# A change to a kernel

A Trainium2 kernel in Tile. Each change is traced through the code before it is run; then its result is given, and at the end why.

## The kernel

This version passes the check below.

~~~python
import heapq
from contextlib import ExitStack
import numpy as np
import concourse.bass as bass
import concourse.tile as tile
from concourse import bass_utils, mybir
F32 = mybir.dt.float32
F16 = mybir.dt.float16
BF = mybir.dt.bfloat16
I32 = mybir.dt.int32
U32 = mybir.dt.uint32
AF = mybir.ActivationFunctionType
ALU = mybir.AluOpType
AX = mybir.AxisListType
PSUM = bass.MemoryType.PSUM
DRAM = bass.MemoryType.DRAM
P = 128
NB = 8
D = 256
MAGIC = 12599808.0
RND = 12582912.0
OFF = {"q": 0, "k": 256, "v": 512, "g": 1024, "gk": 1536}
WID = {"q": 256, "k": 256, "v": 512, "g": 512, "gk": 16}
CW = 1552
NT = 39
CAP = 2048 + P
NROW = 8 * CAP + P
ROW = 264
WE = 3072
CST = [("idf", P), ("tri", P), ("up", P + 1), ("ltrif", P), ("rev", 8), ("ecap", 8), ("jj", NT), ("cj", NT), ("idsf", 16), ("trash", P)]
NCST = sum(k for _, k in CST)
GROUPS = 1, 2, 2, 2, 1
TAGS_A = {
    "A": (3, "ps_ws ptg py pt pt2 pz pd pq pv_ pg pa pax po pto pyo ph0 ph1 pyf"),
    "C": (2, "xT pq2 psc ptr pk ptc cT pout x2T pl pr pvv"),
    "D": (2, "psk"),
    "E": (1, "po2"),
}
TAGS_B = {
    "T": (1, "pcnt pt3x"),
    "H": (4, "phr ph0 ph1 pyf"),
    "G": (1, "pgr"),
    "Y": (2, "pyr"),
}
class Ctx:
    def psum(self, name, dt=F32):
        tag = self.tag[name]
        return self.ps.tile([P, 512 if dt == F32 else 1024], dt, tag=tag, name="p_" + name, bufs=self.pb[tag])
def bc(ap, shape):
    return ap.to_broadcast(shape)
def rsqrt(K, out, v, scale, eps, tag):
    nc = K.nc
    t = K.sm.tile([P, v.shape[1]], F32, tag="rq" + tag, name="rsq")
    nc.scalar.activation(t, v, AF.Ln, scale=scale, bias=K.eps[eps])
    nc.scalar.activation(out, t, AF.Exp, scale=-0.5)
OPT = {"lnl1": "a", "lnl2": "a", "xq0": "a", "xq1": "a", "xg": "a", "oq": "a", "kx": "a", "aX": "a", "gs": "v", "qhi": "a", "qlo": "v", "xThi": "a", "cThi": "a", "x2hi": "v", "x2T": "v", "quant0": "v", "quant1": "v", "quant2": "p", "quant3": "p", "v2": "v", "cu": "a", "x2lo": "p", "oqn": "p", "thg": "p", "g": "p"}
def affine(K, e, out, x, scale, bias):
    nc = K.nc
    if e == "a":
        f = AF.Copy if isinstance(bias, float) else AF.Identity
        nc.scalar.activation(out, x, f, scale=scale, bias=bias)
    else:
        (nc.vector if e == "v" else nc.gpsimd).tensor_scalar(out, x, scale, bias, ALU.mult, ALU.add)
def evac(K, e, out, x, bias=0.0):
    nc = K.nc
    if e == "a":
        nc.scalar.activation(out, x, AF.Copy, bias=bias) if bias else nc.scalar.copy(out, x)
    elif bias:
        nc.vector.tensor_scalar(out, x, bias, None, ALU.add)
    else:
        nc.vector.tensor_copy(out, x)
def eng(K, e):
    return {"v": K.nc.vector, "p": K.nc.gpsimd}[e]
def consts(K, A):
    nc, cp = K.nc, K.cp
    c = cp.tile([P, NCST], F32, name="cst")
    nc.scalar.dma_start(c, A["cst"])
    o = 0
    for n, k in CST:
        setattr(K, n, c[:, o : o + k])
        o += k
    K.idh = cp.tile([P, P], F16, name="idh")
    nc.vector.tensor_copy(K.idh, K.idf)
    K.ones = cp.tile([P, P], F32, name="ones")
    nc.gpsimd.memset(K.ones, 1.0)
    ep = cp.tile([P, 2], F32, name="ep")
    K.eps = {}
    for i, v in enumerate((1e-8, 1e-5)):
        nc.gpsimd.memset(ep[:, i : i + 1], v)
        K.eps[v] = ep[:, i : i + 1]
def s1_weights(K, A):
    nc = K.nc
    wp = K.s1w
    K.tern = wp.tile([P, 2, CW], F16, name="tern")
    K.two = wp.tile([P, 4, D], F16, name="two")
    K.tgk2 = wp.tile([16, D], F16, name="tgk2")
    K.n5 = wp.tile([P, 5, D], F32, name="n5")
    nc.scalar.dma_start(K.n5, A["n5"].partition_broadcast(P))
    lp = K.ld
    wall = lp.tile([P, 2, CW], F32, name="wall")
    nc.sync.dma_start(wall, A["wall"].rearrange("(k p) o -> p k o", p=P))
    wo = lp.tile([P, 4, D], F32, name="wo")
    nc.sync.dma_start(wo, A["wo"].rearrange("(k p) o -> p k o", p=P))
    wgk2 = lp.tile([16, D], F32, name="wgk2")
    nc.sync.dma_start(wgk2, A["wgk2"])
    K.ngk2 = wp.tile([P, 16], F32, name="ngk2")
    nc.sync.dma_start(K.ngk2, A["ngk2"].partition_broadcast(P))
    K.bgk2 = wp.tile([P, D], F32, name="bgk2")
    nc.sync.dma_start(K.bgk2, A["bgk2"].partition_broadcast(P))
    K.xb[1] = load_x(K, A, 1)
    K.no = wp.tile([P, 2 * D], F32, name="no")
    nc.sync.dma_start(K.no, A["no"].partition_broadcast(P))
    wsc = K.cp.tile([P, 7], F32, name="wsc")
    asum = lp.tile([P, 7], F32, name="asum")
    nc.gpsimd.memset(asum, 0.0)
    icnt = lp.tile([P, 7], F32, name="icnt")
    names = ["q", "k", "v", "g", "gk"]
    cnt = [65536, 65536, 131072, 131072, 4096, 4096, 131072]
    for i in range(7):
        nc.gpsimd.memset(icnt[:, i : i + 1], 1.0 / cnt[i])
    junk = lp.tile([P, 1024], BF, name="junk")
    for i, n in enumerate(names):
        w = WID[n]
        v = wall[:, :, OFF[n] : OFF[n] + w]
        if i in (2, 4):
            nc.vector.tensor_reduce(asum[:, i : i + 1], v, AX.XY, ALU.add, apply_absolute_value=True)
        else:
            nc.scalar.activation(junk[:, : 2 * w].rearrange("p (k o) -> p k o", k=2), v, AF.Abs, accum_out=asum[:, i : i + 1])
    nc.vector.tensor_reduce(asum[:16, 5:6], wgk2, AX.X, ALU.add, apply_absolute_value=True)
    nc.scalar.activation(junk.rearrange("p (k o) -> p k o", k=4), wo, AF.Abs, accum_out=asum[:, 6:7])
    ps = K.psum("ps_ws")
    nc.tensor.matmul(ps[:, :7], K.ones, asum, start=True, stop=True)
    nc.vector.tensor_tensor(wsc, ps[:, :7], icnt, ALU.mult)
    nc.vector.tensor_scalar(wsc, wsc, 1e-5, None, ALU.max)
    wr = lp.tile([P, 7], F32, name="wr")
    nc.vector.reciprocal(wr, wsc)
    K.cw = K.cp.tile([P, 7], F32, name="cw")
    nc.vector.tensor_scalar(K.cw, wsc, 512.0 / 127.0, None, ALU.mult)
    def ternary(out, src, sc, en):
        en.tensor_scalar(src, src, sc, RND, ALU.mult, ALU.add)
        nc.vector.tensor_scalar(out, src, -RND, -1.0, ALU.add, ALU.max)
        nc.vector.tensor_scalar(out, out, 1.0, None, ALU.min)
    for i in (4, 0, 1, 2, 3):
        n = names[i]
        w = WID[n]
        ternary(K.tern[:, :, OFF[n] : OFF[n] + w], wall[:, :, OFF[n] : OFF[n] + w], wr[:, i : i + 1],
                nc.vector if i in (4, 0, 1) else nc.gpsimd)
    ternary(K.tgk2, wgk2, wr[:16, 5:6], nc.vector)
    ternary(K.two, wo, wr[:, 6:7], nc.gpsimd)
def act_scales(K, am, rstd, tag):
    nc = K.nc
    _, n, m = am.shape
    mm = K.sm.tile([P, n, m], F32, tag=tag + "mm", name="mm")
    rb = bc(rstd.unsqueeze(2), [P, n, m])
    nc.vector.tensor_tensor(mm, am, rb, ALU.mult)
    nc.vector.tensor_scalar(mm, mm, 1e-5, None, ALU.max)
    s = K.sm.tile([P, n, m], F32, tag=tag + "s", name="s")
    nc.vector.reciprocal(s, mm)
    nc.vector.scalar_tensor_tensor(s, s, 127.0, rb, ALU.mult, ALU.mult)
    return s, mm
def layernorm(K, pre, out, tag):
    nc = K.nc
    st = K.sm.tile([P, 2, 6], F32, tag="lnst" + tag, name="lnst")
    mv = K.sm.tile([P, 2, 2], F32, tag="lnmv" + tag, name="lnmv")
    for c in range(2):
        nc.vector.bn_stats(st[:, c, :], pre[:, c, :])
        nc.vector.bn_aggr(mv[:, c, :], st[:, c, :])
    r = K.sm.tile([P, 2], F32, tag="lnr" + tag, name="lnr")
    rsqrt(K, r, mv[:, :, 1], 1.0, 1e-5, tag)
    nb = K.sm.tile([P, 2], F32, tag="lnb" + tag, name="lnb")
    nc.vector.scalar_tensor_tensor(nb, mv[:, :, 0], -1.0, r, ALU.mult, ALU.mult)
    for c in range(2):
        affine(K, OPT["ln" + tag], out[:, c, :], pre[:, c, :], r[:, c : c + 1], nb[:, c : c + 1])
def load_x(K, A, b):
    xb = K.s1.tile([P, 2, D], F32, tag="xb", name="xb", bufs=K.bf["xb"])
    K.nc.sync.dma_start(xb, A["x"][b * 256 : (b + 1) * 256, :].rearrange("(c p) d -> p c d", p=P))
    return xb
def stage1(K, A, b):
    nc, w, sm = K.nc, K.s1, K.sm
    xb = K.xb.pop(b) if b in K.xb else load_x(K, A, b)
    us = []
    am = sm.tile([P, 2, 5], F32, tag="am", name="am")
    ssq = sm.tile([P, 2], F32, tag="ssq", name="ssq")
    for c in range(2):
        junk = w.tile([P, D], BF, tag="junk", name="junk", bufs=1)
        nc.scalar.activation(junk, xb[:, c, :], AF.Square, accum_out=ssq[:, c : c + 1])
        u = w.tile([P, 5, D], F32, tag="u", name="u", bufs=K.bf["u"])
        nc.gpsimd.tensor_tensor(u, bc(xb[:, c : c + 1, :], [P, 5, D]), K.n5, ALU.mult)
        nc.vector.tensor_reduce(am[:, c, :], u, AX.X, ALU.max, apply_absolute_value=True)
        us.append(u)
    yield 9
    rstd = sm.tile([P, 2], F32, tag="rstd", name="rstd")
    rsqrt(K, rstd, ssq, 1.0 / D, 1e-8, "a")
    s, mm = act_scales(K, am, rstd, "m")
    dq = sm.tile([P, 2, 5], F32, tag="dq", name="dq", bufs=4)
    nc.vector.tensor_tensor(dq, mm, bc(K.cw[:, None, :5], [P, 2, 5]), ALU.mult)
    def quant(i, en, pt, o):
        for c in range(2):
            u = us[c][:, i, :]
            en.tensor_scalar(u, u, s[:, c, i : i + 1], MAGIC, ALU.mult, ALU.add)
            vh = u.bitcast(F16)[:, ::2]
            for k in range(2):
                nc.tensor.transpose(pt[:, o + k * 256 + c * P : o + k * 256 + (c + 1) * P], vh[:, k * P : (k + 1) * P], K.idh)
    pt = K.psum("ptg", F16)
    quant(4, nc.vector, pt, 0)
    xg = w.tile([P, 2, 256], F16, tag="xg", name="xg", bufs=1)
    evac(K, OPT["xg"], xg.rearrange("p k t -> p (k t)"), pt[:, :512], -3.0)
    yield 12
    py = K.psum("py")
    for c in range(2):
        for k in range(2):
            nc.tensor.matmul(py[:, c * 16 : c * 16 + 16], xg[:, k, c * P : (c + 1) * P], K.tern[:, k, OFF["gk"] :],
                             start=(k == 0), stop=(k == 1))
    S2 = [P, 2, 16]
    y1 = sm.tile(S2, F32, tag="y1", name="y1")
    nc.vector.tensor_tensor(y1, py[:, :32].rearrange("p (c r) -> p c r", c=2), bc(dq[:, :, 4:5], S2), ALU.mult)
    sq = sm.tile(S2, F32, tag="ysq", name="ysq")
    nc.vector.tensor_tensor(sq, y1, y1, ALU.mult)
    ms2 = sm.tile([P, 2], F32, tag="ms2", name="ms2")
    nc.vector.tensor_reduce(ms2, sq, AX.X, ALU.add)
    rs2 = sm.tile([P, 2], F32, tag="rs2", name="rs2")
    rsqrt(K, rs2, ms2, 1.0 / 16, 1e-8, "b")
    u2 = sm.tile(S2, F32, tag="yu2", name="yu2")
    nc.vector.tensor_tensor(u2, y1, bc(K.ngk2[:, None, :], S2), ALU.mult)
    am2 = sm.tile([P, 2, 1], F32, tag="pam2", name="pam2")
    nc.vector.tensor_reduce(am2, u2, AX.X, ALU.max, apply_absolute_value=True)
    s2, mm2 = act_scales(K, am2, rs2, "p2")
    dq2 = sm.tile([P, 2], F32, tag="pdq2", name="pdq2")
    nc.vector.tensor_scalar(dq2, mm2[:, :, 0], K.cw[:, 5:6], None, ALU.mult)
    nc.vector.tensor_tensor(u2, u2, bc(s2, S2), ALU.mult)
    nc.vector.tensor_scalar(u2, u2, MAGIC, None, ALU.add)
    yield 14
    skv = sm.tile([P, 2], F32, tag="skv", name="skv", bufs=4)
    nc.vector.tensor_tensor(skv, dq[:, :, 1], dq[:, :, 2], ALU.mult)
    so = sm.tile([P, 2], F32, tag="so", name="so", bufs=4)
    nc.vector.scalar_tensor_tensor(so, dq[:, :, 0], 0.125, dq[:, :, 3], ALU.mult, ALU.mult)
    ng = sm.tile([P, 2], F32, tag="ng", name="ng", bufs=4)
    nc.vector.tensor_scalar(ng, dq[:, :, 3], -1.0, None, ALU.mult)
    xq = w.tile([P, 4, 2, 256], F16, tag="xq", name="xq", bufs=K.bf["xq"])
    for i2 in range(2):
        pt = K.psum("pt", F16)
        quant(2 * i2, eng(K, OPT["quant%d" % (2 * i2)]), pt, 0)
        quant(2 * i2 + 1, eng(K, OPT["quant%d" % (2 * i2 + 1)]), pt, 512)
        evac(K, OPT["xq%d" % i2], xq[:, 2 * i2 : 2 * i2 + 2].rearrange("p a k t -> p (a k t)"), pt, -3.0)
    yield 16
    pt2 = K.psum("pt2", F16)
    for c in range(2):
        nc.tensor.transpose(pt2[:16, c * P : (c + 1) * P], u2[:, c, :].bitcast(F16)[:, ::2], K.idh)
    yq = w.tile([16, 256], F16, tag="yq", name="yq", bufs=1)
    nc.vector.tensor_scalar(yq, pt2[:16, :256], -3.0, None, ALU.add)
    pz = K.psum("pz")
    z = w.tile([P, 2, D], F32, tag="z", name="z", bufs=1)
    for c in range(2):
        nc.tensor.matmul(pz[:, c * D : (c + 1) * D], yq[:, c * P : (c + 1) * P], K.tgk2, start=True, stop=True)
        nc.vector.scalar_tensor_tensor(z[:, c, :], pz[:, c * D : (c + 1) * D], dq2[:, c : c + 1], K.bgk2, ALU.mult, ALU.add)
    e = w.tile([P, 2, D], F32, tag="ge", name="ge", bufs=1)
    nc.scalar.activation(e, z, AF.Abs)
    nc.scalar.activation(e, e, AF.Exp, scale=-1.0)
    nc.scalar.activation(e, e, AF.Ln, bias=1.0)
    nc.scalar.activation(z, z, AF.Relu, scale=-1.0)
    g = w.tile([P, 2, D], F32, tag="g", name="g", bufs=1)
    eng(K, OPT["g"]).tensor_tensor(g, z, e, ALU.add)
    yield 21
    eD = w.tile([P, 2, 257], F32, tag="eD", name="eD", bufs=1)
    eN = w.tile([P, 2, 256], F32, tag="eN", name="eN", bufs=1)
    for d in range(2):
        pd = K.psum("pd")
        nc.tensor.matmul(pd[:, 0:P], g[:, 0, d * P : (d + 1) * P], K.up[:, :P], start=True, stop=True)
        nc.tensor.matmul(pd[:, P : 2 * P + 1], g[:, 1, d * P : (d + 1) * P], K.up, start=True, stop=True)
        nc.scalar.activation(eD[:, d, :], pd[:, :257], AF.Exp)
        nc.scalar.activation(eN[:, d, :], pd[:, :256], AF.Exp, scale=-1.0)
    xf = sm.tile([P, 2], F32, tag="xf", name="xf")
    nc.vector.tensor_tensor(xf, eD[:, :, 127], eD[:, :, 256], ALU.mult)
    qt = w.tile([P, 2, 256], F32, tag="qt", name="qt", bufs=1)
    kt = w.tile([P, 2, 256], F32, tag="kt", name="kt", bufs=1)
    kx = w.tile([P, 2, P], F32, tag="kx", name="kx", bufs=1)
    for n, dst, ex, i in (("q", qt, eD, 0), ("k", kt, eN, 1)):
        pq = K.psum("pq")
        for d in range(2):
            for k in range(2):
                o = OFF[n] + d * P
                nc.tensor.matmul(pq[:, d * 256 : (d + 1) * 256], K.tern[:, k, o : o + P], xq[:, i, k, :], start=(k == 0), stop=(k == 1))
        nc.vector.tensor_tensor(dst, pq.rearrange("p (d t) -> p d t", d=2), ex[:, :, :256], ALU.mult)
    for d in range(2):
        affine(K, OPT["kx"], kx[:, d, :], kt[:, d, :P], xf[:, d : d + 1], 0.0)
    yield 25
    vs = w.tile([P, 2, 512], F32, tag="vs", name="vs", bufs=1)
    gg = []
    for c in range(2):
        pv = K.psum("pv_")
        for k in range(2):
            nc.tensor.matmul(pv, xq[:, 2, k, c * P : (c + 1) * P], K.tern[:, k, OFF["v"] : OFF["v"] + 512], start=(k == 0), stop=(k == 1))
        nc.scalar.activation(vs[:, c, :], pv, AF.Copy, scale=skv[:, c : c + 1])
        pg = K.psum("pg")
        for k in range(2):
            nc.tensor.matmul(pg, xq[:, 3, k, c * P : (c + 1) * P], K.tern[:, k, OFF["g"] : OFF["g"] + 512], start=(k == 0), stop=(k == 1))
        gs = w.tile([P, 512], F32, tag="gs", name="gs", bufs=2)
        evac(K, OPT["gs"], gs, pg)
        th = w.tile([P, 512], F32, tag="th", name="th", bufs=K.bf["th"])
        nc.scalar.activation(th, gs, AF.Exp, scale=ng[:, c : c + 1])
        nc.scalar.activation(th, th, AF.Ln, bias=1.0)
        nc.scalar.activation(th, th, AF.Exp, scale=-1.0)
        eng(K, OPT["thg"]).tensor_tensor(th, th, gs, ALU.mult)
        gg.append(th)
    yield 29
    triB = bc(K.tri[:, None, :], [P, 4, P])
    aD, aX = [], []
    for r in range(2):
        rs_ = slice(r * 64, r * 64 + 64)
        pa = K.psum("pa")
        for j in range(2):
            for c in range(2):
                cs = slice(c * P, (c + 1) * P)
                nc.tensor.matmul(pa[:, (2 * j + c) * P : (2 * j + c + 1) * P], kt[rs_, j, cs], qt[rs_, j, cs], start=True, stop=True)
        a = w.tile([P, 4, P], F32, tag=f"aD{r}", name="aD", bufs=1)
        nc.vector.tensor_tensor(a, pa.rearrange("p (h t) -> p h t", h=4), triB, ALU.mult)
        aD.append(a)
        pa = K.psum("pax")
        for j in range(2):
            nc.tensor.matmul(pa[:, j * P : (j + 1) * P], kx[rs_, j, :], qt[rs_, j, P:], start=True, stop=True)
        a = w.tile([P, 2, P], F32, tag=f"aX{r}", name="aX", bufs=1)
        evac(K, OPT["aX"], a, pa[:, : 2 * P].rearrange("p (h t) -> p h t", h=2))
        aX.append(a)
    yield 33
    am2 = sm.tile([P, 2, 1], F32, tag="am2", name="am2")
    ssq = sm.tile([P, 2], F32, tag="ssq2", name="ssq2")
    for c in range(2):
        po = K.psum("po")
        for h in range(4):
            hs = slice(h * P, (h + 1) * P)
            if c == 0:
                nc.tensor.matmul(po[:, hs], aD[h % 2][:, h // 2 * 2, :], vs[:, 0, hs], start=True, stop=True)
            else:
                nc.tensor.matmul(po[:, hs], aX[h % 2][:, h // 2, :], vs[:, 0, hs], start=True, stop=False)
                nc.tensor.matmul(po[:, hs], aD[h % 2][:, h // 2 * 2 + 1, :], vs[:, 1, hs], start=False, stop=True)
        o2 = gg[c]
        nc.vector.scalar_tensor_tensor(o2, po, so[:, c : c + 1], o2, ALU.mult, ALU.mult)
        junk = w.tile([P, 512], BF, tag="junk2", name="junk2", bufs=1)
        nc.scalar.activation(junk, o2, AF.Square, accum_out=ssq[:, c : c + 1])
        eng(K, OPT["oqn"]).tensor_tensor(o2, o2, K.no, ALU.mult)
        nc.vector.tensor_reduce(am2[:, c, :], o2, AX.X, ALU.max, apply_absolute_value=True)
    yield 40
    rs = sm.tile([P, 2], F32, tag="rs", name="rs")
    rsqrt(K, rs, ssq, 1.0 / 512, 1e-8, "c")
    s2, mm2 = act_scales(K, am2, rs, "o")
    dwo = sm.tile([P, 2], F32, tag="dwo", name="dwo")
    nc.vector.tensor_scalar(dwo, mm2[:, :, 0], K.cw[:, 6:7], None, ALU.mult)
    pt = K.psum("pto", F16)
    for c in range(2):
        v2 = gg[c]
        affine(K, OPT["v2"], v2, v2, s2[:, c, :], MAGIC)
        vh = v2.bitcast(F16)[:, ::2]
        for k in range(4):
            nc.tensor.transpose(pt[:, k * 256 + c * P : k * 256 + (c + 1) * P], vh[:, k * P : (k + 1) * P], K.idh)
    oq = w.tile([P, 4, 256], F16, tag="oq", name="oq", bufs=1)
    evac(K, OPT["oq"], oq.rearrange("p k t -> p (k t)"), pt, -3.0)
    yield 44
    py = K.psum("pyo")
    for c in range(2):
        for k in range(4):
            nc.tensor.matmul(py[:, c * D : (c + 1) * D], oq[:, k, c * P : (c + 1) * P], K.two[:, k, :], start=(k == 0), stop=(k == 3))
        nc.vector.scalar_tensor_tensor(xb[:, c, :], py[:, c * D : (c + 1) * D], dwo[:, c : c + 1], xb[:, c, :], ALU.mult, ALU.add)
    x1 = K.x1p.tile([P, 2, D], F32, tag="x1", name="x1", bufs=K.bf["x1"])
    layernorm(K, xb, x1, "l1")
    K.x1[b] = x1
    yield 49
def s2_prep(K, A):
    nc, cp = K.nc, K.s2c
    K.w4 = cp.tile([P, 2, 2, 4, D], F16, name="w4")
    K.bo = cp.tile([1, 2, D], F16, name="bo")
    K.bq = cp.tile([P, 2], F32, name="bq")
    nc.sync.dma_start(K.bq, A["bq"].rearrange("(c p) -> p c", p=P), allow_slow_non_contiguous=True)
    K.ra = cp.tile([P, 256], F32, name="ra")
    K.khl = K.dp.tile([2, D, NB * 77], F16, name="khl")
    K.vpd = K.dp.tile([NB, 77, 16, 32], F32, name="vpd")
    K.qst = [cp.tile([125, 16, 256], F16, name=f"qst{i}") for i in range(2)]
    K.kst = [cp.tile([125, 16, 77], F16, name=f"kst{i}") for i in range(2)]
    lp = K.ld
    if True:
        split_load(K, K.w4[:, 0].rearrange("p k q o -> p k (q o)"), K.w4[:, 1].rearrange("p k q o -> p k (q o)"), A["w4"].rearrange("(k p) o -> p k o", p=P))
        cx = lp.tile([P, 2, 2, NB * 77], F16, name="cx")
        split_load(K, cx[:, 0], cx[:, 1], A["ctxT"].rearrange("(k p) o -> p k o", p=P))
        yield 5
        bk = lp.tile([P, 2], F32, name="bk")
        nc.sync.dma_start(bk, A["bk"].rearrange("(c p) -> p c", p=P), allow_slow_non_contiguous=True)
        bv = lp.tile([77, D], F32, name="bv")
        nc.sync.dma_start(bv, A["bv"].partition_broadcast(77))
        bo = lp.tile([1, D], F32, name="bof")
        nc.sync.dma_start(bo, A["bo"].unsqueeze(0))
        nc.vector.tensor_copy(K.bo[:, 0], bo)
        nc.vector.tensor_tensor(K.bo[:, 1], bo, K.bo[:, 0], ALU.subtract)
        mi = lp.tile([P, 2, 77], I32, name="mi")
        nc.sync.dma_start(mi, A["mask"].rearrange("(c p) k -> p c k", p=P))
        mf = lp.tile([P, 2, 77], F32, name="mf")
        nc.vector.tensor_copy(mf, mi)
        nc.vector.tensor_scalar(mf, mf, 0.0, None, ALU.not_equal)
        ra = lp.tile([P, 2], F32, name="ra_")
        nc.vector.tensor_reduce(ra, mf, AX.X, ALU.max)
        dg = lp.tile([P, 2, P], F32, name="dg")
        for c in range(2):
            nc.vector.tensor_scalar(dg[:, c, :], K.idf, ra[:, c : c + 1], None, ALU.mult)
        pt = K.psum("ptr")
        nc.tensor.matmul(pt[:, :256], K.ones, dg.rearrange("p c t -> p (c t)"), start=True, stop=True)
        nc.vector.tensor_copy(K.ra, pt[:, :256])
        mti = lp.tile([77, 256], I32, name="mti")
        nc.sync.dma_start(mti, A["maskT"])
        mtf = lp.tile([77, 256], F32, name="mtf")
        nc.vector.tensor_copy(mtf, mti)
        neg = lp.tile([77, 256], F16, name="neg")
        nc.vector.tensor_scalar(neg, mtf, 0.0, -30000.0, ALU.is_equal, ALU.mult)
        for i in range(2):
            yield 10 + i
            nc.sync.dma_start(K.qst[i][48:125, :, :], bc(neg.unsqueeze(1), [77, 16, 256]))
            nc.sync.dma_start(K.kst[i][48:125, :, :], bc(K.idh[:77, None, :77], [77, 16, 77]))
        yield 15
        kh = lp.tile([P, 2, 2, NB * 77], F16, name="kh")
        H = NB * 77 // 2
        for d in range(2):
            for n in range(2):
                yield 15 + 3 * (2 * d + n)
                pk = K.psum("pk")
                i = 0
                for wi, xi in ((0, 0), (0, 1), (1, 0)):
                    for k in range(2):
                        nc.tensor.matmul(pk[:, :H], K.w4[:, wi, k, 1, d * P : (d + 1) * P], cx[:, xi, k, n * H : (n + 1) * H],
                                         start=(i == 0), stop=(i == 5))
                        i += 1
                nc.scalar.activation(kh[:, d, 0, n * H : (n + 1) * H], pk[:, :H], AF.Identity, bias=bk[:, d : d + 1])
                nc.vector.scalar_tensor_tensor(kh[:, d, 1, n * H : (n + 1) * H], pk[:, :H], bk[:, d : d + 1],
                                               kh[:, d, 0, n * H : (n + 1) * H], ALU.add, ALU.subtract)
        for d in range(2):
            nc.sync.dma_start(K.khl[:, d * P : (d + 1) * P, :].rearrange("a p t -> p a t"), kh[:, d])
        for b in range(NB):
            yield 30 + 3 * b
            pv = K.psum("pvv")
            i = 0
            for xi, wi in ((0, 0), (0, 1), (1, 0)):
                for k in range(2):
                    nc.tensor.matmul(pv[:77, :D], cx[:, xi, k, b * 77 : (b + 1) * 77], K.w4[:, wi, k, 2, :], start=(i == 0), stop=(i == 5))
                    i += 1
            vp = lp.tile([77, 16, 32], F32, tag="vp", name="vp", bufs=2)
            nc.gpsimd.memset(vp, 0.0)
            nc.gpsimd.memset(vp[:, :, 16:17], 1.0)
            nc.vector.tensor_tensor(vp[:, :, :16], pv[:77, :D].rearrange("p (h d) -> p h d", d=16), bv.rearrange("p (h d) -> p h d", d=16), ALU.add)
            nc.sync.dma_start(K.vpd[b], vp)
def split_T(K, src, name, w, bufs):
    nc = K.nc
    pt = K.psum(name)
    for c in range(2):
        for k in range(2):
            nc.tensor.transpose(pt[:, k * 256 + c * P : k * 256 + (c + 1) * P], src[:, c, k * P : (k + 1) * P], K.idf)
    t = w.tile([P, 2, 2, 256], F16, tag=name, name=name, bufs=bufs)
    ptv = pt.rearrange("p (k t) -> p k t", k=2)
    evac(K, OPT[name + "hi"], t[:, 0], ptv)
    nc.vector.tensor_tensor(t[:, 1], ptv, t[:, 0], ALU.subtract)
    return t
def stage2(K, A, b):
    nc, w = K.nc, K.s2
    x1 = K.x1[b]
    qst, kst = K.qst[b % 2], K.kst[b % 2]
    for r, hl in ((0, 0), (16, 0), (32, 1)):
        nc.sync.dma_start(kst[r : r + 16, :, :], K.khl[hl, :, b * 77 : (b + 1) * 77].rearrange("(h r) k -> r h k", r=16))
    vp = w.tile([77, 16, 32], F32, tag="vp", name="vpl", bufs=2)
    nc.sync.dma_start(vp, K.vpd[b])
    xT = split_T(K, x1, "xT", w, 1)
    pq = K.psum("pq2")
    q = w.tile([P, 2, 2, 256], F16, tag="qhl", name="qhl", bufs=1)
    qf = w.tile([P, 2, 256], F32, tag="qf", name="qf", bufs=1)
    for d in range(2):
        o = pq[:, d * 256 : (d + 1) * 256]
        i = 0
        for wi, xi in ((0, 0), (0, 1), (1, 0)):
            for k in range(2):
                nc.tensor.matmul(o, K.w4[:, wi, k, 0, d * P : (d + 1) * P], xT[:, xi, k, :], start=(i == 0), stop=(i == 5))
                i += 1
        nc.vector.scalar_tensor_tensor(qf[:, d, :], o, K.bq[:, d : d + 1], K.ra, ALU.add, ALU.mult)
    evac(K, OPT["qhi"], q[:, 0], qf)
    eng(K, OPT["qlo"]).tensor_tensor(q[:, 1], qf, q[:, 0], ALU.subtract)
    qd = K.dp.tile([2, D, 256], F16, tag="qd", name="qd", bufs=2)
    for hl in range(2):
        nc.sync.dma_start(qd[hl].rearrange("(d p) t -> p d t", p=P), q[:, hl])
    for r, hl in ((0, 0), (16, 1), (32, 0)):
        nc.sync.dma_start(qst[r : r + 16, :, :], qd[hl].rearrange("(h r) t -> r h t", r=16))
    yield 10
    m = K.sm.tile([P, 2, 16], F32, tag="m", name="m")
    for c in range(2):
        for h0, nh in ((0, 6), (6, 6), (12, 4)):
            ps = K.psum("psc")
            for h in range(h0, h0 + nh):
                nc.tensor.matmul(ps[:, (h - h0) * 77 : (h - h0 + 1) * 77], qst[0:125, h, c * P : (c + 1) * P], kst[0:125, h, :], start=True, stop=True)
            nc.vector.tensor_reduce(m[:, c, h0 : h0 + nh], ps[:, : nh * 77].rearrange("p (h k) -> p h k", h=nh), AX.X, ALU.max)
    yield 16
    mh = K.sm.tile([P, 2, 16], F16, tag="mh", name="mh")
    nc.vector.tensor_scalar(mh, m, -1.0, None, ALU.mult)
    ctx = w.tile([P, 2, D], F32, tag="ctx", name="ctx", bufs=1)
    for g in range(2):
        yield 22 + 5 * g
        po = K.psum("po2")
        for hp in range(4):
            ps = K.psum("psk")
            pe = w.tile([77, 2, 256], F32, tag="pe", name="pe", bufs=K.bf["pe"])
            for j in range(2):
                h = g * 8 + hp * 2 + j
                nc.tensor.matmul(ps[:77, j * 256 : (j + 1) * 256], kst[0:125, h, :], qst[0:125, h, :], start=True, stop=False)
                for c in range(2):
                    nc.tensor.matmul(ps[:77, j * 256 + c * P : j * 256 + (c + 1) * P], bc(mh[:, c, h : h + 1], [P, 77]), K.idh, start=False, stop=(c == 1))
            nc.scalar.activation(pe, ps[:77, :].rearrange("p (j t) -> p j t", j=2), AF.Exp, scale=0.25)
            for j in range(2):
                hh = hp * 2 + j
                r = (hh % 4) * 32
                nc.tensor.matmul(po[r : r + 32, (hh // 4) * 256 : (hh // 4 + 1) * 256], vp[:, g * 8 + hh, :], pe[:, j, :], start=True, stop=True, tile_position=(0, r))
        cu = w.tile([P, 2, 256], F32, tag="cu", name="cu", bufs=2)
        evac(K, OPT["cu"], cu, po.rearrange("p (a t) -> p a t", a=2))
        pt = K.psum("ptc")
        for c in range(2):
            for a in range(2):
                nc.tensor.transpose(pt[:, (2 * c + a) * P : (2 * c + a + 1) * P], cu[:, a, c * P : (c + 1) * P], K.idf)
        ptv = pt.rearrange("p (c h e) -> p c h e", c=2, e=32)
        rc = K.sm.tile([P, 2, 8], F32, tag="rc", name="rc")
        nc.vector.reciprocal(rc, ptv[:, :, :, 16])
        nc.vector.tensor_tensor(ctx[:, :, g * P : (g + 1) * P].rearrange("p c (h e) -> p c h e", e=16), ptv[:, :, :, :16],
                                bc(rc.unsqueeze(3), [P, 2, 8, 16]), ALU.mult)
    yield 32
    cT = split_T(K, ctx, "cT", w, 1)
    yield 36
    po = K.psum("pout")
    for c in range(2):
        for hl in range(2):
            nc.tensor.matmul(po[:, c * D : (c + 1) * D], K.oneh[:1, :], K.bo[:, hl], start=(hl == 0), stop=False)
        i = 1
        for xi, wi in ((0, 0), (0, 1), (1, 0)):
            for k in range(2):
                nc.tensor.matmul(po[:, c * D : (c + 1) * D], cT[:, xi, k, c * P : (c + 1) * P], K.w4[:, wi, k, 3, :], start=False, stop=(i == 6))
                i += 1
    x1b = w.tile([P, 2, D], F32, tag="x1b", name="x1b", bufs=1)
    nc.vector.tensor_tensor(x1b, po.rearrange("p (c d) -> p c d", c=2), x1, ALU.add)
    r0, nr = K.rg[b]
    o = 2 * (b - r0)
    if b == r0:
        K.xr = K.s2b.tile([P, 2 * nr, ROW], U32, tag="xrow", name="xrow", bufs=2)
        K.pl = K.sm.tile([P, 2 * nr, 8], F32, tag="pl", name="plg")
    x2 = x1b
    layernorm(K, x1b, x2, "l2")
    nc.sync.dma_start(K.acc[b * 256 : (b + 1) * 256, :].rearrange("(c p) d -> p c d", p=P), x2)
    yield 43
    xh = K.xr.bitcast(F16)[:, o : o + 2, : 2 * D].rearrange("p c (a d) -> p c a d", a=2)
    evac(K, OPT["x2hi"], xh[:, :, 0], x2)
    eng(K, OPT["x2lo"]).tensor_tensor(xh[:, :, 1], x2, xh[:, :, 0], ALU.subtract)
    pt = K.psum("x2T", F16)
    for c in range(2):
        for i in range(4):
            nc.tensor.transpose(pt[:, i * 256 + c * P : i * 256 + (c + 1) * P], xh[:, c, i // 2, i % 2 * P : (i % 2 + 1) * P], K.idh)
    xT = K.s2b.tile([P, 2, 2, 256], F16, tag="x2T", name="x2T", bufs=K.bf["x2T"])
    evac(K, OPT["x2T"], xT.rearrange("p a k t -> p (a k t)"), pt)
    nc.sync.dma_start(K.x2d[b], xT)
    pl = K.psum("pl")
    for c in range(2):
        i = 0
        for xi, wi in ((0, 0), (0, 1), (1, 0)):
            for k in range(2):
                nc.tensor.matmul(pl[:, c * 8 : c * 8 + 8], xT[:, xi, k, c * P : (c + 1) * P], K.gw[:, wi, k, :], start=(i == 0), stop=(i == 5))
                i += 1
    nc.vector.tensor_copy(K.pl[:, o : o + 2, :], pl[:, :16].rearrange("p (c e) -> p c e", c=2))
    yield 46
def ffn(K, wa, wc, xT, mode, w):
    nc = K.nc
    N = 256
    g = w.tile([P, 2, 4, N], F16, tag="gsh", name="gsh", bufs=1)
    for q in range(2):
        hs = []
        for half in range(2):
            ph = K.psum("ph%d" % half)
            for j in range(2):
                o = half * 512 + (q * 2 + j) * P
                i = 0
                for wi, xi in ((0, 0), (0, 1), (1, 0)):
                    for k in range(2):
                        nc.tensor.matmul(ph[:, j * N : (j + 1) * N], wa(wi, k, o), xT[:, xi, k, :], start=(i == 0), stop=(i == 5))
                        i += 1
            hs.append(ph)
            yield 5 * (2 * q + half)
        a = w.tile([P, 512], F32, tag="fa", name="fa", bufs=2)
        if mode == "silu":
            nc.scalar.activation(a, hs[0], AF.Silu)
        else:
            nc.scalar.activation(a, hs[0], AF.Exp, scale=-1.0)
            nc.scalar.activation(a, a, AF.Ln, bias=1.0)
            nc.scalar.activation(a, a, AF.Exp, scale=-1.0)
            nc.vector.tensor_tensor(a, a, hs[0], ALU.mult)
        nc.vector.tensor_tensor(a, a, hs[1], ALU.mult)
        av = a.rearrange("p (j t) -> p j t", j=2)
        nc.scalar.copy(g[:, 0, q * 2 : q * 2 + 2], av)
        nc.gpsimd.tensor_tensor(g[:, 1, q * 2 : q * 2 + 2], av, g[:, 0, q * 2 : q * 2 + 2], ALU.subtract)
    yield 18
    py = K.psum("pyf")
    for c in range(2):
        i = 0
        for gi, wi in ((0, 0), (0, 1), (1, 0)):
            for k in range(4):
                nc.tensor.matmul(py[:, c * D : (c + 1) * D], g[:, gi, k, c * P : (c + 1) * P], wc(wi, k), start=(i == 0), stop=(i == 11))
                i += 1
    K.py = py
def moe_consts(K, A):
    nc, cp = K.nc, K.cp
    K.ws = cp.tile([P, 2, WE], F16, name="ws")
    K.gw = cp.tile([P, 2, 2, 8], F16, name="gw")
    K.gb = cp.tile([P, 8], F32, name="gb")
    nc.sync.dma_start(K.gb, A["gb"].partition_broadcast(P))
    K.ltri = cp.tile([P, P], F16, name="ltri")
    nc.vector.tensor_copy(K.ltri, K.ltrif)
    K.oneh = cp.tile([P, P], F16, name="oneh")
    nc.gpsimd.memset(K.oneh, 1.0)
    K.cum = cp.tile([P, 8], F16, name="cum")
    nc.gpsimd.memset(K.cum, 0.0)
    K.ids = cp.tile([P, 16], U32, name="ids")
    nc.vector.tensor_copy(K.ids, K.idsf)
    zrow = cp.tile([P, ROW], U32, name="zrow")
    nc.gpsimd.memset(zrow.bitcast(F32), 0.0)
    K.xd = K.dp.tile([2048 + P, ROW], U32, name="xd")
    nc.sync.dma_start(K.xd[2048:, :], zrow)
    K.xl = K.dp.tile([NROW, 1], U32, name="xl")
    lf = cp.tile([P, P], U32, name="lf")
    nc.vector.tensor_copy(lf, K.trash)
    for i in range(0, NROW // P, P):
        n = min(P, NROW // P - i)
        nc.sync.dma_start(K.xl[i * P : (i + n) * P, :].rearrange("(t p) o -> t (p o)", p=P), lf[:n])
    K.acc = K.dp.tile([2048 + P, D], F32, name="acc")
    nc.sync.dma_start(K.acc[2048:, :], zrow[:, :256].bitcast(F32))
    K.x2d = K.dp.tile([NB, P, 2, 2, 256], F16, name="x2d")
def moe_prep(K, A):
    nc = K.nc
    gwf = K.ld.tile([P, 2, 8], F32, name="gwf")
    nc.sync.dma_start(gwf, A["gwT"].rearrange("(k p) e -> p k e", p=P))
    nc.vector.tensor_copy(K.gw[:, 0], gwf)
    nc.vector.tensor_tensor(K.gw[:, 1], gwf, K.gw[:, 0], ALU.subtract)
def split_load(K, hi, lo, src):
    nc = K.nc
    nc.gpsimd.dma_start(hi, src, max_dma_last_dim=4096)
    nc.vector.tensor_scalar(lo, hi, -1.0, None, ALU.mult)
    nc.gpsimd.dma_start(lo, src, accum_op=ALU.add, max_dma_last_dim=4096)
def route(K, A, b, nb):
    n = 2 * nb
    nc, w, sm = K.nc, K.s2, K.sm
    xru = K.xr
    S3 = [P, n, 8]
    def t3(n, dt=F32):
        return sm.tile(S3, dt, tag="r_" + n, name="r_" + n, bufs=1)
    def t2(n):
        return sm.tile([P, S3[1]], F32, tag="r_" + n, name="r_" + n, bufs=1)
    mx, ls, ex, sm_, rc, p_, bi = t2("mx"), t3("ls"), t3("ex"), t2("sm"), t2("rc"), t3("p"), t3("bi")
    nc.vector.tensor_reduce(mx, K.pl, AX.X, ALU.max)
    nc.vector.tensor_tensor(ls, K.pl, bc(mx.unsqueeze(2), S3), ALU.subtract)
    nc.scalar.activation(ex, ls, AF.Exp)
    nc.vector.tensor_reduce(sm_, ex, AX.X, ALU.add)
    nc.vector.reciprocal(rc, sm_)
    nc.vector.tensor_tensor(p_, ex, bc(rc.unsqueeze(2), S3), ALU.mult)
    nc.vector.tensor_tensor(bi, p_, bc(K.gb[:, None, :], S3), ALU.add)
    rev = bc(K.rev[:, None, :], S3)
    ohs = []
    for j in range(2):
        m, eq, r, oh = t2(f"m{j}"), t3(f"eq{j}"), t2(f"r{j}"), t3(f"oh{j}")
        nc.vector.tensor_reduce(m, bi, AX.X, ALU.max)
        nc.vector.tensor_tensor(eq, bi, bc(m.unsqueeze(2), S3), ALU.is_equal)
        nc.vector.tensor_tensor(eq, eq, rev, ALU.mult)
        nc.vector.tensor_reduce(r, eq, AX.X, ALU.max)
        nc.vector.tensor_tensor(oh, rev, bc(r.unsqueeze(2), S3), ALU.is_equal)
        ohs.append(oh)
        if j == 0:
            bi2 = t3("bi2")
            nc.vector.scalar_tensor_tensor(bi2, oh, -1e30, bi, ALU.mult, ALU.add)
            bi = bi2
    selh = t3("selh", F16)
    nc.vector.tensor_tensor(selh, ohs[0], ohs[1], ALU.add)
    nc.vector.tensor_tensor(xru[:, :, 256:264].bitcast(F32), p_, selh, ALU.mult)
    nc.sync.dma_start(K.xd[b * 256 : (b + nb) * 256, :].rearrange("(c p) r -> p c r", p=P), xru)
    pr = K.psum("pr")
    for c in range(n):
        o = pr[:, c * 8 : c * 8 + 8]
        nc.tensor.matmul(o, K.ltri, selh[:, c, :], start=True, stop=False)
        for c2 in range(c):
            nc.tensor.matmul(o, K.oneh, selh[:, c2, :], start=False, stop=False)
        nc.tensor.matmul(o, K.oneh, K.cum, start=False, stop=True)
    cs = sm.tile([P, 8], F32, tag="r_cs2", name="r_cs2", bufs=1)
    nc.vector.tensor_reduce(cs, selh.rearrange("p c e -> p e c"), AX.X, ALU.add)
    nc.vector.tensor_tensor(K.cum, K.cum, cs, ALU.add)
    rk = t3("rk")
    nc.vector.tensor_tensor(rk, pr[:, : 8 * n].rearrange("p (c e) -> p c e", c=n), bc(K.ecap[:, None, :], S3), ALU.add)
    pos = sm.tile([P, 2, n], F32, tag="r_pos", name="r_pos", bufs=1)
    for j in range(2):
        t = t3(f"pt{j}")
        nc.vector.tensor_tensor(t, ohs[j], rk, ALU.mult)
        nc.vector.tensor_reduce(pos[:, j, :], t, AX.X, ALU.add)
    posu = sm.tile([P, 2, n], U32, tag="r_posu", name="r_posu", bufs=2)
    nc.vector.tensor_copy(posu, pos)
    for j in range(2):
        for c in range(n):
            nc.gpsimd.indirect_dma_start(K.xl, bass.IndirectOffsetOnAxis(ap=posu[:, j, c : c + 1], axis=0), K.ids[:, 2 * b + c : 2 * b + c + 1], None)
def shared(K, A, b, mode):
    nc, w = K.nc, K.s2b
    ws = K.ws
    wa = ws[:, :, :2048].rearrange("p a (k o) -> p a k o", k=2)
    wc = ws[:, :, 2048:].rearrange("p a (k o) -> p a k o", k=4)
    ac = w.tile([P, 2, D], F32, tag="ac", name="ac", bufs=1)
    xT = w.tile([P, 2, 2, 256], F16, tag="xsh", name="xsh", bufs=2)
    nc.sync.dma_start(xT, K.x2d[b])
    av = K.acc[b * 256 : (b + 1) * 256, :].rearrange("(c p) d -> p c d", p=P)
    nc.sync.dma_start(ac, av)
    yield from ffn(K, lambda wi, k, o: wa[:, wi, k, o : o + P], lambda wi, k: wc[:, wi, k, :], xT, mode, w)
    nc.vector.tensor_tensor(ac, K.py.rearrange("p (c d) -> p c d", c=2), ac, ALU.add)
    nc.sync.dma_start(av, ac)
def table(K, A):
    nc, cp = K.nc, K.s3
    ps = K.psum("pcnt")
    nc.tensor.matmul(ps[:, :8], K.oneh, K.cum, start=True, stop=True)
    cnt = cp.tile([P, 8], F32, name="cnt")
    nc.vector.tensor_copy(cnt, ps[:, :8])
    te = cp.tile([P, 9], F32, name="te")
    nc.vector.memset(te[:, 0:1], 0.0)
    nt = cp.tile([P, 8], F32, name="nt")
    nc.vector.tensor_scalar(nt, cnt, 1.0 / 128, 127.0 / 128 - 0.5 + 1.0 / 256, ALU.mult, ALU.add)
    nc.vector.tensor_scalar(nt, nt, RND, -RND, ALU.add, ALU.add)
    for e in range(8):
        nc.vector.tensor_tensor(te[:, e + 1 : e + 2], te[:, e : e + 1], nt[:, e : e + 1], ALU.add)
    S = [P, 9, NT]
    ge = cp.tile(S, F32, name="ge")
    nc.vector.tensor_tensor(ge, bc(K.jj[:, None, :], S), bc(te.unsqueeze(2), S), ALU.is_ge)
    S = [P, 8, NT]
    K.oh = cp.tile([P, NT, 8], F32, name="oh")
    nc.vector.tensor_tensor(K.oh.rearrange("p j e -> p e j"), ge[:, :8], ge[:, 1:], ALU.subtract)
    ce = cp.tile([P, 8], F32, name="ce")
    nc.vector.scalar_tensor_tensor(ce, te[:, :8], -128.0, K.ecap, ALU.mult, ALU.add)
    tt = cp.tile([P, NT, 8], F32, name="tt")
    nc.vector.tensor_tensor(tt, K.oh, bc(ce[:, None, :], [P, NT, 8]), ALU.mult)
    r = cp.tile([P, NT], F32, name="rr_")
    nc.vector.tensor_reduce(r, tt, AX.X, ALU.add)
    nc.vector.scalar_tensor_tensor(r, K.jj, 128.0, r, ALU.mult, ALU.add)
    t = cp.tile([P, NT], F32, name="tj")
    nc.vector.tensor_tensor(t, ge[:, 8, :], K.cj, ALU.mult)
    nc.vector.tensor_tensor(r, r, t, ALU.add)
    K.ri = cp.tile([P, NT], I32, name="ri")
    nc.vector.tensor_copy(K.ri, r)
    ex = cp.tile([P, NT], F32, name="exj")
    nc.vector.tensor_reduce(ex, ge[:, 1:8].rearrange("p e j -> p j e"), AX.X, ALU.add)
    K.ei = cp.tile([P, NT], I32, name="ei")
    nc.vector.tensor_copy(K.ei, ex)
def routed(K, A):
    nc, w, wr = K.nc, K.s3, K.wr
    for j in range(NT):
        row = nc.sync.value_load(K.ri[0:1, j : j + 1], min_val=0, max_val=8 * CAP)
        e = nc.tensor.value_load(K.ei[0:1, j : j + 1], min_val=0, max_val=7)
        il = w.tile([P, 1], U32, tag="il", name="il", bufs=NT)
        nc.sync.dma_start(il, K.xl[bass.ds(row, P), :])
        xr = w.tile([P, ROW], U32, tag="xr", name="xr", bufs=5)
        nc.gpsimd.indirect_dma_start(xr, None, K.xd, bass.IndirectOffsetOnAxis(ap=il, axis=0))
        xh = xr.bitcast(F16)
        pt = K.psum("pt3x", F16)
        for i in range(4):
            nc.tensor.transpose(pt[:, i * P : (i + 1) * P], xh[:, i * P : (i + 1) * P], K.idh)
        xT = w.tile([P, 2, 2, P], F16, tag="xTr", name="xTr", bufs=3)
        nc.scalar.copy(xT.rearrange("p a k t -> p (a k t)"), pt[:, :512])
        tw = w.tile([P, 8], F32, tag="tw", name="tw", bufs=3)
        ws = w.tile([P, 1], F32, tag="ws", name="ws", bufs=3)
        nc.vector.tensor_tensor(tw, xr[:, 256:264].bitcast(F32), K.oh[:, j, :], ALU.mult)
        nc.vector.tensor_reduce(ws, tw, AX.X, ALU.add)
        hs = []
        for half in range(2):
            ph = K.psum("phr")
            i = 0
            for k in range(2):
                for xi, wi in ((0, 0), (0, 1), (1, 0)):
                    o = k * 1024 + half * 512
                    nc.tensor.matmul(ph, xT[:, xi, k, :], wr[:, bass.ds(e, 1), wi, o : o + 512].rearrange("p a o -> p (a o)"),
                                     start=(i == 0), stop=(i == 5))
                    i += 1
            hs.append(ph)
        a = w.tile([P, 512], F32, tag="fr", name="fr", bufs=3)
        nc.scalar.activation(a, hs[0], AF.Silu)
        nc.vector.scalar_tensor_tensor(a, hs[1], ws, a, ALU.mult, ALU.mult)
        ah = w.tile([P, 2, 512], F16, tag="ah", name="ah", bufs=2)
        nc.vector.tensor_copy(ah[:, 0], a)
        nc.vector.tensor_tensor(ah[:, 1], a, ah[:, 0], ALU.subtract)
        pg = K.psum("pgr", F16)
        for i in range(8):
            nc.tensor.transpose(pg[:, i * P : (i + 1) * P], ah[:, i // 4, i % 4 * P : (i % 4 + 1) * P], K.idh)
        g = w.tile([P, 2, 512], F16, tag="gr", name="gr", bufs=2)
        nc.vector.tensor_copy(g.rearrange("p a t -> p (a t)"), pg)
        py = K.psum("pyr")
        i = 0
        for k in range(4):
            for gi, wi in ((0, 0), (0, 1), (1, 0)):
                o = 2048 + k * D
                nc.tensor.matmul(py[:, :D], g[:, gi, k * P : (k + 1) * P], wr[:, bass.ds(e, 1), wi, o : o + D].rearrange("p a o -> p (a o)"),
                                 start=(i == 0), stop=(i == 11))
                i += 1
        y = w.tile([P, D], F32, tag="yr", name="yr", bufs=3)
        nc.scalar.copy(y, py[:, :D])
        nc.gpsimd.indirect_dma_start(K.acc, bass.IndirectOffsetOnAxis(ap=il, axis=0), y, None, compute_op=ALU.add)
def final(K, A):
    nc, w = K.nc, K.s3
    v = lambda ap, b: ap[b * 256 : (b + 1) * 256, :].rearrange("(c p) d -> p c d", p=P)
    st = w.tile([P, 2 * NB, 6], F32, name="fst")
    mv = w.tile([P, 2 * NB, 2], F32, name="fmv")
    r = w.tile([P, 2 * NB], F32, name="frs")
    nb = w.tile([P, 2 * NB], F32, name="fnb")
    H = NB // 2
    for h in range(2):
        fin = []
        for b in range(h * H, (h + 1) * H):
            a = w.tile([P, 2, D], F32, tag="fin", name="fin", bufs=NB)
            nc.sync.dma_start(a, v(K.acc, b))
            for c in range(2):
                nc.vector.bn_stats(st[:, 2 * b + c, :], a[:, c, :])
                nc.vector.bn_aggr(mv[:, 2 * b + c, :], st[:, 2 * b + c, :])
            fin.append((b, a))
        hs = slice(2 * H * h, 2 * H * (h + 1))
        rsqrt(K, r[:, hs], mv[:, hs, 1], 1.0, 1e-5, "f")
        nc.vector.scalar_tensor_tensor(nb[:, hs], mv[:, hs, 0], -1.0, r[:, hs], ALU.mult, ALU.mult)
        for b, a in fin:
            for c in range(2):
                i = 2 * b + c
                if c == 0:
                    nc.scalar.activation(a[:, c, :], a[:, c, :], AF.Identity, scale=r[:, i : i + 1], bias=nb[:, i : i + 1])
                else:
                    nc.vector.tensor_scalar(a[:, c, :], a[:, c, :], r[:, i : i + 1], nb[:, i : i + 1], ALU.mult, ALU.add)
            nc.sync.dma_start(v(A["out"], b), a)
def interleave(streams):
    heap = [(t, i, t, g) for i, (t, g) in enumerate(streams)]
    heapq.heapify(heap)
    n = len(heap)
    while heap:
        now, i, t0, g = heapq.heappop(heap)
        try:
            dt = next(g)
        except StopIteration as e:
            for t, g2 in e.value or ():
                heapq.heappush(heap, (now + t, n, now + t, g2))
                n += 1
            continue
        heapq.heappush(heap, (t0 + dt, i, t0, g))
SC = {"T": 30, "s1": 1.8, "s2": 1.8, "d2": 0, "sh": 1.0, "ex": 4.0, "gap": 0}
def body(tc, A):
    nc = tc.nc
    K = Ctx()
    K.nc, K.tc = nc, tc
    K.bf = {"xb": 4, "u": 2, "xq": 2, "th": 4, "x1": 3, "pe": 2, "x2T": 2}
    K.x1 = {}
    nc.scalar.preload_act_table_set("natural_log_exp_and_others")
    SH = 7
    with ExitStack() as es:
        K.cp = es.enter_context(tc.tile_pool(name="cp", bufs=1))
        K.sm = es.enter_context(tc.tile_pool(name="sm", bufs=2))
        K.dp = es.enter_context(tc.tile_pool(name="dp", bufs=1, space=DRAM))
        esp = ExitStack()
        K.tag = {n: t for t, (_, ns) in TAGS_A.items() for n in ns.split()}
        K.pb = {t: k for t, (k, _) in TAGS_A.items()}
        K.ps = esp.enter_context(tc.tile_pool(name="ps", bufs=1, space=PSUM))
        es2 = ExitStack()
        K.s2c = es2.enter_context(tc.tile_pool(name="s2c", bufs=1))
        es1 = ExitStack()
        K.s1w = es1.enter_context(tc.tile_pool(name="s1w", bufs=1, side="right"))
        K.s1 = es1.enter_context(tc.tile_pool(name="s1", bufs=1, side="right"))
        K.xb = {0: load_x(K, A, 0)}
        consts(K, A)
        K.x1p = es2.enter_context(tc.tile_pool(name="x1p", bufs=1))
        esl = ExitStack()
        K.ld = esl.enter_context(tc.tile_pool(name="ld", bufs=1))
        s1_weights(K, A)
        K.nw = 0
        pin = tc.keep_in_program_order
        K.rg = {}
        b = 0
        for n in GROUPS:
            for i in range(n):
                K.rg[b + i] = (b, n)
            b += n
        def experts():
            for i in range(16):
                e, h = divmod(i, 2)
                hi, lo = K.wr[:, e, 0], K.wr[:, e, 1]
                if h == 0:
                    pin(nc.gpsimd.dma_start(hi, A["wffn"][e], max_dma_last_dim=4096))
                    nc.vector.tensor_scalar(lo, hi, -1.0, None, ALU.mult)
                else:
                    pin(nc.gpsimd.dma_start(lo, A["wffn"][e], accum_op=ALU.add, max_dma_last_dim=4096))
                yield SC["ex"] * (i + 1)
        def scaled(g, f, lab):
            r = 0
            for r in g:
                yield r * f
        def prep():
            moe_consts(K, A)
            yield from s2_prep(K, A)
            moe_prep(K, A)
            esl.close()
            K.s2 = es2.enter_context(tc.tile_pool(name="s2", bufs=1, reuse_waits="tile"))
            K.s2b = es2.enter_context(tc.tile_pool(name="s2b", bufs=1, reuse_waits="tile"))
        def s1(b):
            yield from scaled(stage1(K, A, b), SC["s1"], b)
            if b == 4:
                split_load(K, K.ws[:, 0], K.ws[:, 1], A["wffn"][8])
            more = [(SC["d2"], s2(b))]
            if b == NB - 1:
                es1.close()
                K.s4 = es.enter_context(tc.tile_pool(name="s4", bufs=1, side="right", reuse_waits="tile"))
                K.wr = K.s4.tile([P, 8, 2, WE], F16, name="wr")
                more += [(SC["d2"], experts()), (SC["d2"], early())]
            return more
        def s2(b):
            yield from scaled(stage2(K, A, b), SC["s2"], b)
            if b == K.rg[b][0] + K.rg[b][1] - 1:
                route(K, A, *K.rg[b])
            done.add(b)
        def early():
            t = 0
            for b in range(SH):
                while b not in done:
                    t += 1
                    yield t
                for r in shared(K, A, b, "exp"):
                    yield t + r * SC["sh"]
                t += 24 * SC["sh"]
        done = set()
        interleave([(b * SC["T"], s1(b)) for b in range(NB)] + [(20, prep())])
        es2.close()
        esp.close()
        K.tag = {n: t for t, (_, ns) in TAGS_B.items() for n in ns.split()}
        K.pb = {t: k for t, (k, _) in TAGS_B.items()}
        K.ps = es.enter_context(tc.tile_pool(name="ps2", bufs=1, space=PSUM, reuse_waits="tile"))
        K.s3 = es.enter_context(tc.tile_pool(name="s3", bufs=1, reuse_waits="tile"))
        K.s2b = K.s3
        table(K, A)
        for b in range(SH, NB):
            for _ in shared(K, A, b, "silu"):
                pass
        routed(K, A)
        final(K, A)
def host(inputs):
    f = {k: np.asarray(v) for k, v in inputs.items()}
    a = lambda n: f["L0_attn_" + n]
    o = {}
    o["x"] = f["x"].reshape(2048, 256)
    o["wall"] = np.concatenate([a("wq").T, a("wk").T, a("wv").T, a("wg").T, a("wgk1").T], axis=1)
    o["wo"] = a("wo").T
    o["wgk2"] = a("wgk2").T
    o["n5"] = np.stack([a("nq"), a("nk"), a("nv"), a("ng"), a("ngk1")])
    o["no"], o["ngk2"], o["bgk2"] = a("no"), a("ngk2"), a("bgk2")
    z = lambda n: f["L0_xattn_" + n]
    o["w4"] = np.concatenate([z("W_q").T, z("W_k").T, z("W_v").T, z("W_o").T], axis=1)
    o["bq"], o["bk"], o["bv"], o["bo"] = z("b_q"), z("b_k"), z("b_v"), z("b_o")
    o["ctxT"] = f["ctx_1024"].reshape(8 * 77, 256).T
    o["mask"] = f["mask_1x1xSxS2_if1"].reshape(256, 77)
    o["maskT"] = o["mask"].T
    s = np.arange(P)[:, None]
    t = np.arange(P)[None, :]
    one = np.ones((P, 1))
    e = np.arange(8)[None, :]
    j = np.arange(NT)[None, :]
    c = {
        "idf": np.eye(P), "tri": s <= t, "ltrif": s < t,
        "up": np.concatenate([(s <= t).astype(np.float32) - (s <= 63), s <= 63], axis=1) / -16.0,
        "rev": one * (8 - e), "ecap": one * (e * CAP), "jj": one * j, "cj": one * (8 * CAP - 128 * j),
        "idsf": s + 128 * np.arange(16)[None, :], "trash": 2048 + t + 0 * s,
    }
    o["cst"] = np.concatenate([c[n] for n, _ in CST], axis=1).astype(np.float32)
    m = lambda n: f["L0_ffn_" + n]
    rows = lambda w, k: np.swapaxes(np.swapaxes(w, -1, -2).reshape(-1, k, P, w.shape[-2]), 1, 2)
    w1, w3, w2 = (np.concatenate([m("w" + n), m("sw" + n)[None]], axis=0) for n in "132")
    o["wffn"] = np.concatenate([np.concatenate([rows(w1, 2), rows(w3, 2)], axis=3).reshape(9, P, 2048), rows(w2, 4).reshape(9, P, 1024)], axis=2)
    o["gwT"], o["gb"] = m("gate_w").T, m("gate_bias")
    return {k: np.ascontiguousarray(v) for k, v in o.items()}
_OUT = ("out_0_dram", (2048, 256))
def kernel(**inputs):
    import concourse.bacc as _bacc
    from concourse.bass_utils import run_bass_kernel_spmd as _run
    nc = _bacc.Bacc("TRN2", target_bir_lowering=False, num_devices=1)
    arrays, A = {}, {}
    for name, a in host(inputs).items():
        arrays[f"in_{name}_dram"] = a
        A[name] = nc.dram_tensor(f"in_{name}_dram", a.shape, mybir.dt.from_np(a.dtype), kind="ExternalInput").ap()
    A["out"] = nc.dram_tensor(_OUT[0], _OUT[1], F32, kind="ExternalOutput").ap()
    with tile.TileContext(nc, schedule_with_timeline_sim=True) as tc:
        body(tc, A)
    r = _run(nc, [arrays], core_ids=[0])
    return r.results[0][_OUT[0]].reshape(8, 256, 256)
~~~

## The check

Each version is built for the chip and then run in the instruction-level simulator with its race detector on. The run must end, and the outputs must be finite and agree with the reference within bounds. A version can fail by a data race, a semaphore race, a deadlock, NaN or inf, wrong values, a read of memory that it has not written, or a refusal by the build. The simulator fills memory that was never written with NaN and refuses most reads of bytes that still belong to an earlier tile. Tile gives a tile its slot at its first write; tiles of one tag take their slots in the order in which the code first writes them, while other ready work may be reordered; a deadlock over slots is found when the kernel is built. The race detector takes semaphore waits and drains, with what follows from them, as order. Queue order serves between TensorE's matmuls and transposes, except in the row-tile case below; on another engine it does not order a compute instruction's write after an earlier compute instruction's read, whatever the distance. It also counts as data races, when nothing orders them, two engines on one PSUM bank and 32-partition quadrant, reads included; two matmuls from different row tiles of one tiling mode into one bank and quadrant; and two Pool instructions in which different Q7 cores both read or both write the same 16 partitions, the cores being counted from each operand's start partition. A wait on an engine's compute instruction covers its earlier compute instructions. Most reads of SBUF or PSUM bytes last written under another tensor's name are refused, padding included.

## Change 1, to the kernel above

~~~diff
--- before.py
+++ after.py
@@ -73,6 +73,8 @@
     return {"v": K.nc.vector, "p": K.nc.gpsimd}[e]
 def consts(K, A):
     nc, cp = K.nc, K.cp
+    K.n5 = K.s1w.tile([P, 5, D], F32, name="n5")
+    nc.scalar.dma_start(K.n5, A["n5"].partition_broadcast(P))
     c = cp.tile([P, NCST], F32, name="cst")
     nc.scalar.dma_start(c, A["cst"])
     o = 0
@@ -94,8 +96,6 @@
     K.tern = wp.tile([P, 2, CW], F16, name="tern")
     K.two = wp.tile([P, 4, D], F16, name="two")
     K.tgk2 = wp.tile([16, D], F16, name="tgk2")
-    K.n5 = wp.tile([P, 5, D], F32, name="n5")
-    nc.scalar.dma_start(K.n5, A["n5"].partition_broadcast(P))
     lp = K.ld
     wall = lp.tile([P, 2, CW], F32, name="wall")
     nc.sync.dma_start(wall, A["wall"].rearrange("(k p) o -> p k o", p=P))
@@ -141,11 +141,13 @@
         nc.vector.tensor_scalar(out, src, -RND, -1.0, ALU.add, ALU.max)
         nc.vector.tensor_scalar(out, out, 1.0, None, ALU.min)
     for i in (4, 0, 1, 2, 3):
+        yield 10 if i == 4 else 27
         n = names[i]
         w = WID[n]
         ternary(K.tern[:, :, OFF[n] : OFF[n] + w], wall[:, :, OFF[n] : OFF[n] + w], wr[:, i : i + 1],
                 nc.vector if i in (4, 0, 1) else nc.gpsimd)
-    ternary(K.tgk2, wgk2, wr[:16, 5:6], nc.vector)
+        if i == 4:
+            ternary(K.tgk2, wgk2, wr[:16, 5:6], nc.vector)
     ternary(K.two, wo, wr[:, 6:7], nc.gpsimd)
 def act_scales(K, am, rstd, tag):
     nc = K.nc
@@ -635,7 +637,7 @@
     nc.vector.tensor_tensor(K.gw[:, 1], gwf, K.gw[:, 0], ALU.subtract)
 def split_load(K, hi, lo, src):
     nc = K.nc
-    nc.gpsimd.dma_start(hi, src, max_dma_last_dim=4096)
+    K.tc.keep_in_program_order(nc.gpsimd.dma_start(hi, src, max_dma_last_dim=4096))
     nc.vector.tensor_scalar(lo, hi, -1.0, None, ALU.mult)
     nc.gpsimd.dma_start(lo, src, accum_op=ALU.add, max_dma_last_dim=4096)
 def route(K, A, b, nb):
@@ -864,7 +866,6 @@
         K.x1p = es2.enter_context(tc.tile_pool(name="x1p", bufs=1))
         esl = ExitStack()
         K.ld = esl.enter_context(tc.tile_pool(name="ld", bufs=1))
-        s1_weights(K, A)
         K.nw = 0
         pin = tc.keep_in_program_order
         K.rg = {}
@@ -920,7 +921,7 @@
                     yield t + r * SC["sh"]
                 t += 24 * SC["sh"]
         done = set()
-        interleave([(b * SC["T"], s1(b)) for b in range(NB)] + [(20, prep())])
+        interleave([(b * SC["T"], s1(b)) for b in range(NB)] + [(0, s1_weights(K, A)), (20, prep())])
         es2.close()
         esp.close()
         K.tag = {n: t for t, (_, ns) in TAGS_B.items() for n in ns.split()}
~~~

### Trace

1. Hunks in order.
- `consts`: allocates `K.n5` from `K.s1w` ([P,5,D] F32) and loads it on the scalar queue ahead of `cst`.
- `s1_weights` head: drops that allocation and load.
- `s1_weights` loop: adds `yield 10 if i == 4 else 27`, making it a generator; `ternary(K.tgk2, ...)` moves to trip i=4.
- `split_load`: wraps the `hi` DMA in `K.tc.keep_in_program_order`.
- `body`: drops the direct call `s1_weights(K, A)` and adds `(0, s1_weights(K, A))` to `interleave`.

2. `K.n5` in `consts`. Is `K.s1w` open there? `K.s1w = es1.enter_context(...)` and `K.s1 = ...` precede `consts(K, A)`. Its size is 5·256·4 = 5120 bytes per partition, moved and not added. Does opening `s1` on top of `s1w` fix the size of `s1w` too early? The old code also ran `load_x(K, A, 0)` in `s1` before any `s1w` tile, so that sequence is not new. `K.tc` is set at the top of `body`. No space sum is needed.

3. Who runs first at time 0? Heap entries are (t, i, ...); stream indices 0 to 7 are `s1(b)`, 8 is `s1_weights`, 9 is `prep`. `s1(0)` therefore pops before the weights. Does its first segment need something the weights create? It reads `K.xb.pop(0)`, set before `consts`; `K.n5`, now from `consts`; and pools `sm` and `s1`. It reaches `yield 9` without `K.cw`, `K.tern` or PSUM. Had `K.n5` stayed in `s1_weights`, this would raise an attribute error; the first hunk closes it.

4. Next pop is (0, 8): `s1_weights` runs to its first yield. That creates `tern`, `two`, `tgk2`, `wall`, `wo`, `wgk2`, `ngk2`, `bgk2`, `K.xb[1]`, `K.no`, the sums, `ps_ws`, `wsc`, `wr` and `K.cw`. It resumes at `t0 + dt` = 0 + 10 = 10.

5. By hand from there:
- 10: i=4 writes the gk columns of `tern`, then `tgk2`; next yield gives 27.
- 16.2 (9·1.8): `s1(0)` reads `K.cw` in `dq`, written by the time-0 segment; it fills `xg`.
- 20: `prep` runs `moe_consts` and the two split loads, then yields to 25.
- 21.6: `s1(0)` multiplies `K.tern[:, k, OFF["gk"]:]`. That slice is 1536:1552, exactly the 16 columns written at 10.
- 25: `prep` continues, yielding to 30.
- 25.2: `quant` 0 to 3, which need `us` and `s`, and `K.idh` from `consts`.
- 27: i=0. The remaining yields also give 27, since `t0 + dt` is absolute, so i=1,2,3 and `ternary(K.two, ...)` follow immediately. StopIteration has value None, and `e.value or ()` takes it.
- 28.8: `K.tgk2` is read, traced after its write at 10.
- 37.8: the q and k columns are read, after 27. Then v and g at 45, and `K.two` at 79.2.

Every read is traced after its write, so Tile records the RAW dependency.

6. Batch 1 starts at 30 with `K.xb.pop(1)`; `K.xb[1]` exists from time 0, the second `xb` allocation as before. The last batch starts at 210, far after the weights are done.

7. Could `esl.close()` free `ld` under live weights? `prep` reaches it only after `yield 30 + 3 * b` with b=7, time 20+51 = 71. The last `ld` use by the weights is traced at 27. Names in `ld` (`wall`, `wo`, `wgk2`, `asum`, `icnt`, `junk`, `wr`) do not meet `cx`, `bk`, `mi`, `kh`, `vp`. All weight tiles of `ld` are requested before the first yield. This closes.

8. Slot deadlock? `ps_ws` shares PSUM tag A (3 buffers) and is still its first tile, because the first segment of `s1(0)` takes no PSUM. Its reader `wsc` is in the same segment. Tag `u` has two slots: batch 0 writes both at 0 and the last quant is traced at 25.2; batch 1 writes at 30. Nothing from the weights waits on `u`. No cycle.

9. The in-place ternary: `wall` is read by Abs sums traced before, then overwritten by column range. q, k and gk go to vector, v and g to gpsimd for the first operation; all full-partition operands start at partition 0, so each Q7 core stays on its 16 partitions. Tile carries the cross-engine ordering.

10. The pinned `hi` DMA: does it constrain itself against something later? Its printed callers are two in `s2_prep` and one at b=4; all source data is external and the destinations `w4`, `cx` and `ws` are fresh. The inner behaviour of `keep_in_program_order` is not printed, but an order that follows tracing points only backwards, and `experts` uses it on the same form of DMA. The accumulate into `lo` still follows the vector write by a tile dependency; the Trainium skill's DMA page asks for such completion ordering, and Tile supplies the wait.

11. No fault is found. The riskiest new access is the time-0 read of `K.n5` by `s1(0)` ahead of the weight stream, closed by the load now in `consts`; next is `K.tern` gk at 21.6, closed by the write at 10. A pass is forecast, with residual doubt on how pinning affects scheduling.

Verdict before the run: it passes the check (chance of passing: 88 in 100).

### Result

The version passed the check.

## Why change 1 passed

A near version read memory that it had not written, or went out of bounds:

~~~text
RuntimeError: Attempt to read data for sbuf tensor tgk2_109 (id: 20) accessed memory that's uninitialized
~~~

From that version to this one:

~~~diff
--- before.py
+++ after.py
@@ -142,10 +142,11 @@
         nc.vector.tensor_scalar(out, out, 1.0, None, ALU.min)
     for i in (4, 0, 1, 2, 3):
-        yield 10 if i == 4 else 30
+        yield 10 if i == 4 else 27
         n = names[i]
         w = WID[n]
         ternary(K.tern[:, :, OFF[n] : OFF[n] + w], wall[:, :, OFF[n] : OFF[n] + w], wr[:, i : i + 1],
                 nc.vector if i in (4, 0, 1) else nc.gpsimd)
-    ternary(K.tgk2, wgk2, wr[:16, 5:6], nc.vector)
+        if i == 4:
+            ternary(K.tgk2, wgk2, wr[:16, 5:6], nc.vector)
     ternary(K.two, wo, wr[:, 6:7], nc.gpsimd)
 def act_scales(K, am, rstd, tag):
~~~

The rule comes from the code and the message: Tile can only make a reader wait for a write traced before it, so in `interleave` a weight must be written at an earlier time than its first read. The case that failed is `K.tgk2`. `s1(0)` multiplies by it in `pz` after `yield 16`, at 16·1.8 = 28.8.

In the near version `ternary(K.tgk2, wgk2, wr[:16, 5:6], nc.vector)` stood after the loop, and the later trips waited on `yield 30`. Its write was therefore traced at 30, after the read, and the simulator refused: "sbuf tensor tgk2_109 (id: 20) accessed memory that's uninitialized".

This version puts that call under `if i == 4:`, reached at 10. That alone orders the write; changing 30 to 27 would also have put the old tail call before 28.8. The other weights are also written before they are read: the gk columns are written at 10 and read at 21.6, q and k are written at 27 and read at 37.8, v and g are read at 45, and `K.two` at 79.2. `K.n5` is read at time 0 by `s1(0)`, which pops before the weight stream, so its load in `consts` is needed.

On a chip. No chip run of this version is shown, and a pass in the simulator leaves that open.

The trace in hindsight. The forecast was right. Step 5 decided it, by working the heap times: `tgk2` written at 10, read at 28.8. Step 11 ranked `K.n5` first and the gk columns next, and did not single out `K.tgk2`, the tensor the near version lost to a margin of 1.2 (30 against 28.8). Step 10 rested partly on unprinted `keep_in_program_order`; the pass settles that the pinned `hi` loads build and run in the simulator here. It also settles the slot question of step 8 for this build.

To carry over. When straight-line setup becomes a generator in a time-ordered interleave, compute for each tensor the absolute time at which its write is traced and at which its first read is traced, including writes left after the last yield.
